# A change to a kernel

A Trainium2 kernel in Tile for eight cores. Each change is traced through the code before it is run; then its result is given, and at the end why.

## The inputs

From the reference program:

~~~python
kernel_name = 'mk_seq_preln_d1_jaxref_r4_785af5'
~~~

The reference program's inputs, by name, type and shape, before any split over the cores:

~~~text
L0_attn_x: bfloat16 [32, 512, 256]
L0_attn_Wq: bfloat16 [256, 256]
L0_attn_Wk: bfloat16 [256, 256]
L0_attn_Wv: bfloat16 [256, 256]
L0_attn_Wu: bfloat16 [256, 256]
L0_attn_bu: bfloat16 [256]
L0_ffn_W_r: bfloat16 [256, 256]
L0_ffn_W_k: bfloat16 [256, 256]
L0_ffn_W_v: bfloat16 [256, 256]
L0_ffn_mu_r: bfloat16 [256]
L0_ffn_mu_k: bfloat16 [256]
~~~

## The kernel

This version passes the check below.

~~~python
import numpy as np
from concourse import bass, mybir
BF = mybir.dt.bfloat16
F32 = mybir.dt.float32
ACT = mybir.ActivationFunctionType
ALU = mybir.AluOpType
NB = 4
T = 512
C = 256
NCORES = 8
ND = 2
RC_MAX = 1e25
RC_MIN = 1e-30
def input_shard_spec():
    return {"L0_attn_x": (("core_a", "core_b", "hbm"), None, None)}
def _np_bf16(a):
    return a.astype(mybir.dt.np(BF))
def kernel(tc, ins, outs):
    nc = tc.nc
    x_d = ins["L0_attn_x"]
    out_d = outs[0]
    half = 128
    theta = (1.0 / 10000.0 ** (np.arange(half, dtype=np.float32) / np.float32(half))).astype(np.float32)
    ang = theta[:, None] * np.arange(T, dtype=np.float32)[None, :]
    cs_np = np.stack([np.cos(ang), np.sin(ang)], axis=1).astype(np.float32)
    cs_d = nc.inline_tensor(_np_bf16(cs_np.reshape(128, 2 * T)), name="rope_cs")
    id_d = nc.inline_tensor(_np_bf16(np.eye(128, dtype=np.float32)), name="ident")
    aug_d = nc.inline_tensor(_np_bf16(np.stack([np.zeros((4, 4 * T)), np.ones((4, 4 * T))]).astype(np.float32)), name="aug")
    ET = mybir.EngineType
    from contextlib import ExitStack
    with ExitStack() as es:
        const = es.enter_context(tc.tile_pool(name="const", bufs=1))
        wk = es.enter_context(tc.tile_pool(name="wk", bufs=2))
        wk4 = es.enter_context(tc.tile_pool(name="wk4", bufs=5))
        wkp = es.enter_context(tc.tile_pool(name="wkp", bufs=10))
        ps_s = es.enter_context(tc.tile_pool(name="ps_s", bufs=3, space=bass.MemoryType.PSUM))
        ps_av = es.enter_context(tc.tile_pool(name="ps_av", bufs=1, space=bass.MemoryType.PSUM))
        ps_m = es.enter_context(tc.tile_pool(name="ps_m", bufs=1, space=bass.MemoryType.PSUM))
        every = const.tile([128, 2 * NB - 2, NCORES, 2 * C], BF, name="every")
        evl = [const.tile([128, NCORES, C + (2 if i == 2 else 0)], BF, name=f"evl{i}") for i in range(4)]
        main = es.enter_context(ExitStack())
        cc_ = main.enter_context(tc.collective(replica_groups=[list(range(8))],
                                               shared_outs=[every[:]] + [e[:] for e in evl], sems=2 * NB + 2))
        engines = {ET.PE, ET.Activation, ET.DVE, ET.Pool, ET.SP}
        main.enter_context(tc.manual_schedule(engines=engines))
        def mt(shape, dt, name):
            return ps_m.tile(shape, dt, tag="m", name=name)
        def st_(shape, dt, name):
            return ps_s.tile(shape, dt, tag="s", name=name)
        xt = [const.tile([128, 4, C], BF, name=f"x{b}") for b in range(NB)]
        ident = const.tile([128, 128], BF, name="identb")
        cs = const.tile([128, 2, T], BF, name="cs")
        def load_x(b, t0, t1, eng):
            eng.dma_start(out=xt[b][:, t0:t1, :],
                              in_=x_d[b, 128 * t0:128 * t1].rearrange("(a p) c -> p a c", p=128))
        def load_w(name, perm, eng):
            w = const.tile([128, 2, C], BF, name="w_" + name)
            src = ins[name]
            pat = "(p a) c -> p a c" if perm else "(a p) c -> p a c"
            eng.dma_start(out=w[:], in_=src[:, :].rearrange(pat, a=2))
            return w
        load_x(0, 0, 2, nc.sync)
        w_q = load_w("L0_attn_Wq", True, nc.scalar)
        load_x(0, 2, 4, nc.sync)
        nc.scalar.dma_start(out=ident[:], in_=id_d[:, :])
        nc.sync.dma_start(out=cs[:].rearrange("p a t -> p (a t)"), in_=cs_d[:, :])
        w_k = load_w("L0_attn_Wk", True, nc.scalar)
        w_v = load_w("L0_attn_Wv", False, nc.scalar)
        load_x(1, 0, 4, nc.sync)
        late = {}
        for key, name in (("r", "L0_ffn_W_r"), ("u", "L0_attn_Wu"), ("k", "L0_ffn_W_k"), ("v", "L0_ffn_W_v")):
            late[key] = load_w(name, False, nc.sync)
        mhalf = const.tile([128, 4], F32, name="mhalf")
        nc.gpsimd.memset(mhalf[:], -0.5)
        mu = const.tile([128, 2, 2], F32, name="mu")
        bu = const.tile([128, C], F32, name="bu")
        bub = const.tile([128, C], BF, name="bub")
        avg = const.tile([128, 128], BF, name="avg")
        qk = [const.tile([128, 4, 2, T], BF, name=f"qk{i}") for i in range(2)]
        va = [const.tile([128, 4, 16, 17], BF, name=f"va{i}") for i in range(2)]
        nc.vector.memset(qk[0][:].rearrange("p a b t -> p (a b t)").bitcast(F32), 0.0)
        nc.gpsimd.memset(va[0][:, :, :, 16:17], 1.0)
        def late_loads():
            for b in range(2, NB):
                load_x(b, 0, 4, nc.sync)
            nc.gpsimd.dma_start(out=mu[:, 0, :], in_=ins["L0_ffn_mu_r"][:].rearrange("(a p) -> p a", p=128))
            nc.gpsimd.dma_start(out=mu[:, 1, :], in_=ins["L0_ffn_mu_k"][:].rearrange("(a p) -> p a", p=128))
            nc.gpsimd.dma_start(out=bu[:], in_=ins["L0_attn_bu"][:].unsqueeze(0).broadcast_to([128, C]))
            nc.gpsimd.memset(qk[1][:].rearrange("p a b t -> p (a b t)").bitcast(F32), 0.0)
            nc.gpsimd.memset(va[1][:, :, :, 16:17], 1.0)
            nc.gpsimd.memset(avg[:], 1.0 / 128)
            nc.gpsimd.tensor_copy(bub[:], bu[:])
        def transpose_w(w, p):
            for cc in range(2):
                for dd in range(2):
                    nc.tensor.transpose(p[:, cc, dd * 128:(dd + 1) * 128], w[:, dd, cc * 128:(cc + 1) * 128], ident[:])
        def wt_tile(name):
            return const.tile([128, 2, C], BF, name="wt_" + name)
        ffw = {}
        def ffn_u():
            p = mt([128, 2, C], BF, "pw")
            transpose_w(late["u"], p)
            ffw["u"] = wt_tile("u")
            nc.vector.tensor_copy(ffw["u"][:], p[:])
        def ffn_plain(key):
            p = mt([128, 2, C], BF, "pw")
            transpose_w(late[key], p)
            ffw[key] = wt_tile("f" + key)
            nc.vector.tensor_copy(ffw[key][:], p[:])
        def fold_mu(key, i):
            a, bb = (w_q, w_k) if i == 0 else (w_v, late["u"])
            nc.gpsimd.tensor_tensor(out=a[:], in0=ffw[key][:], in1=mu[:, i, :].unsqueeze(2).broadcast_to([128, 2, C]), op=ALU.mult)
            nc.gpsimd.tensor_tensor(out=bb[:], in0=ffw[key][:], in1=a[:], op=ALU.subtract)
            ffw[key + "a"], ffw[key + "b"] = a, bb
        def ffn_v():
            p = mt([128, 2, C], BF, "pw")
            transpose_w(late["v"], p)
            ffw["v"] = wt_tile("v2")
            nc.vector.tensor_scalar_mul(ffw["v"][:], p[:], 0.5)
        def ln_stats(src, n):
            st = wk4.tile([128, n, 6], F32, tag=f"st{n}", name="st")
            mv = wk4.tile([128, n, 2], F32, tag=f"mv{n}", name="mv")
            rs = wk4.tile([128, n], F32, tag=f"rs{n}", name="rs")
            for i in range(n):
                nc.vector.bn_stats(out=st[:, i, :], in_=src[:, i, :])
            for i in range(n):
                nc.vector.bn_aggr(out=mv[:, i, :], in_=st[:, i, :])
            nc.vector.tensor_scalar(out=rs[:], in0=mv[:, :, 1], scalar1=1e-5, scalar2=None, op0=ALU.add)
            nc.gpsimd.tensor_tensor(out=rs[:], in0=rs[:], in1=mhalf[:, :n], op=ALU.pow)
            return mv, rs
        def ln_apply(src, n, out, mv, rs):
            for i in range(n):
                nc.vector.tensor_scalar(out=out[:, i, :], in0=src[:, i, :], scalar1=mv[:, i, 0:1],
                                        scalar2=rs[:, i:i + 1], op0=ALU.subtract, op1=ALU.mult)
        rcs = const.tile([128, 4 * NB, 2, 8, 1], F32, name="rcs")
        state = {}
        xnT = [None] * NB
        xb = [None] * NB
        def pre_stats(b, h):
            state[("mv", h)] = ln_stats(xt[b][:, 2 * h:2 * h + 2, :], 2)
        def pre_apply(b):
            xn = wk.tile([128, 4, C], BF, tag="xn", name="xn")
            state["xn"] = xn
            for h in range(2):
                ln_apply(xt[b][:, 2 * h:2 * h + 2, :], 2, xn[:, 2 * h:2 * h + 2, :], *state[("mv", h)])
        def pre_xb(b, t0):
            if t0 == 0:
                xb[b] = wk.tile([128, 4, C], F32, tag="xb", name="xb")
            for t in range(t0, t0 + 2):
                nc.gpsimd.tensor_tensor(out=xb[b][:, t, :], in0=xt[b][:, t, :], in1=bu[:], op=ALU.add)
        def pre_xnT(b):
            xn = state["xn"]
            p = mt([128, 2, T], BF, "pxt")
            for cc in range(2):
                for t in range(4):
                    nc.tensor.transpose(p[:, cc, t * 128:(t + 1) * 128], xn[:, t, cc * 128:(cc + 1) * 128], ident[:])
            xnT[b] = wk.tile([128, 2, T], BF, tag="xnT", name="xnT")
            nc.vector.tensor_copy(xnT[b][:], p[:])
        def proj(b, w_i, e, p, t0, t1):
            wt = (wt_q, wt_k)[w_i]
            wtv = wt[:].rearrange("p a (e d) -> p a e d", e=2)
            for cc in range(2):
                nc.tensor.matmul(p, lhsT=wtv[:, cc, e, :], rhs=xnT[b][:, cc, t0:t1], start=(cc == 0), stop=(cc == 1))
        def pre_proj(b, w_i, e):
            if e == 0:
                state[("tt", w_i)] = wk.tile([128, 4, T], BF, tag="ropet", name="ropet")
            p = mt([128, T], F32, "pqk")
            proj(b, w_i, e, p[:], 0, T)
            eo = wk.tile([128, T], BF, tag="eo", name="eo")
            nc.vector.tensor_copy(eo[:], p[:])
            state[("eo", w_i, e)] = eo
        def pre_cs(w_i, e, eng):
            eng.tensor_tensor(out=state[("tt", w_i)][:, 2 * e:2 * e + 2, :],
                              in0=state[("eo", w_i, e)][:].unsqueeze(1).broadcast_to([128, 2, T]), in1=cs[:], op=ALU.mult)
        def rope(b, w0, w1, eng_re, eng_im, tt, t0, t1, tag, q2=None):
            n = t1 - t0
            pool = wk if tag == "f" else const
            re = pool.tile([128, w1 - w0, n], BF, tag="re" + tag, name="re")
            im = pool.tile([128, w1 - w0, n], BF, tag="im" + tag, name="im")
            eng_re.tensor_tensor(out=re[:], in0=tt[:, :, 0, :], in1=tt[:, :, 3, :], op=ALU.subtract)
            eng_im.tensor_tensor(out=im[:], in0=tt[:, :, 1, :], in1=tt[:, :, 2, :], op=ALU.add)
            for g in range(4):
                for r, (t_, q_) in enumerate(((re, nc.sync), (im, q2 or nc.sync))):
                    q_.dma_start(out=qk[b % 2][r:128:4, g, w0:w1, t0:t1], in_=t_[32 * g:32 * g + 32, :, :])
        def pre_v(b, tp, p=None, eng=None):
            if p is None:
                p = mt([128, 2, C], F32, "pv")
            for t in range(2):
                tok = (2 * tp + t) * 128
                for cc in range(2):
                    nc.tensor.matmul(p[:, t, :], lhsT=xnT[b][:, cc, tok:tok + 128], rhs=wt_v[:, cc, :],
                                     start=(cc == 0), stop=(cc == 1))
            if eng is None:
                nc.vector.tensor_copy(va[b % 2][:, 2 * tp:2 * tp + 2, :, 0:16],
                                      p[:].rearrange("p t (h d) -> p t h d", d=16))
            else:
                nc.scalar.copy(va[b % 2][:, 2 * tp:2 * tp + 2, :, 0:16],
                               p[:].rearrange("p t (h d) -> p t h d", d=16))
        x2T = [None] * NB
        def post_at(u):
            at = state[("attn", u)]
            p = mt([128, 2, 256], BF, "pat")
            for cc in range(2):
                for t in range(2):
                    nc.tensor.transpose(p[:, cc, t * 128:(t + 1) * 128], at[:, t, cc * 128:(cc + 1) * 128], ident[:])
            atT = wk.tile([128, 2, 256], BF, tag="atT", name="atT")
            nc.vector.tensor_copy(atT[:], p[:])
            state[("atT", u)] = atT
        def post_wu(u):
            b, qh = divmod(u, 2)
            atT = state[("atT", u)]
            p2 = mt([128, 2, C], F32, "pwu")
            for t in range(2):
                for cc in range(2):
                    nc.tensor.matmul(p2[:, t, :], lhsT=atT[:, cc, t * 128:(t + 1) * 128], rhs=ffw["u"][:, cc, :],
                                     start=(cc == 0), stop=(cc == 1))
            x1 = wk.tile([128, 2, C], F32, tag="x1", name="x1")
            nc.vector.tensor_tensor(out=x1[:], in0=p2[:], in1=xb[b][:, 2 * qh:2 * qh + 2, :], op=ALU.add)
            state[("x1", u)] = x1
        def post_stats(u):
            state["mv2"] = ln_stats(state[("x1", u)], 2)
        def post_apply(u):
            x2n = wk.tile([128, 2, C], BF, tag="x2n", name="x2n")
            ln_apply(state[("x1", u)], 2, x2n, *state["mv2"])
            state["x2n"] = x2n
        def post_x2T(u):
            b, qh = divmod(u, 2)
            x2n = state["x2n"]
            p = mt([128, 2, 256], BF, "px2")
            for cc in range(2):
                for t in range(2):
                    nc.tensor.transpose(p[:, cc, t * 128:(t + 1) * 128], x2n[:, t, cc * 128:(cc + 1) * 128], ident[:])
            if qh == 0:
                x2T[b] = wk.tile([128, 2, 2 + T], BF, tag="x2T", name="x2T")
                nc.vector.memset(x2T[b][:, :, 0:2], 0.0)
            o = 2 + 256 * qh
            xx = x2T[b]
            nc.vector.tensor_copy(xx[:, :, o:o + 256], p[:])
            dx = wk.tile([128, 2, 256], BF, tag="dx", name="dx")
            xp = xx[:, :, o - 1:o + 255]
            nc.vector.tensor_tensor(out=dx[:], in0=xx[:, :, o:o + 256], in1=xp, op=ALU.subtract)
            xk = wk.tile([128, 2, 256], BF, tag="xk", name="xk")
            xr = wk.tile([128, 2, 256], BF, tag="xr", name="xr")
            state[("xk", u)], state[("xr", u)] = xk, xr
            state["dx"] = dx
        def post_mix(u, eng_r):
            b, qh = divmod(u, 2)
            o = 2 + 256 * qh
            xp, dx, xk, xr = x2T[b][:, :, o - 1:o + 255], state["dx"], state[("xk", u)], state[("xr", u)]
            for cc in range(2):
                nc.vector.scalar_tensor_tensor(out=xk[:, cc, :], in0=dx[:, cc, :], scalar=mu[:, 1, cc:cc + 1],
                                               in1=xp[:, cc, :], op0=ALU.mult, op1=ALU.add)
            if eng_r is None:
                return
            if eng_r is nc.vector:
                for cc in range(2):
                    nc.vector.scalar_tensor_tensor(out=xr[:, cc, :], in0=dx[:, cc, :], scalar=mu[:, 0, cc:cc + 1],
                                                   in1=xp[:, cc, :], op0=ALU.mult, op1=ALU.add)
                return
            nc.gpsimd.tensor_tensor(out=xr[:], in0=dx[:], in1=mu[:, 0, :].unsqueeze(2).broadcast_to([128, 2, 256]),
                                    op=ALU.mult)
            nc.gpsimd.tensor_tensor(out=xr[:], in0=xr[:], in1=xp, op=ALU.add)
        def post_k(u):
            xk = state[("xk", u)]
            p = mt([128, 2, 256], F32, "pk")
            for f in range(2):
                for cc in range(2):
                    nc.tensor.matmul(p[:, f, :], lhsT=ffw["k"][:, cc, f * 128:(f + 1) * 128],
                                     rhs=xk[:, cc, :], start=(cc == 0), stop=(cc == 1))
            ks = wk.tile([128, 2, 256], BF, tag="ks", name="ks")
            rk = wk.tile([128, 2, 256], BF, tag="rk", name="rk")
            nc.vector.tensor_scalar_max(rk[:], p[:], 0.0)
            nc.vector.tensor_tensor(out=ks[:], in0=rk[:], in1=rk[:], op=ALU.mult)
            state[("ks", u)] = ks
        def post_r(u):
            xr = state[("xr", u)]
            p2 = mt([128, 2, C], F32, "pr")
            for t in range(2):
                for cc in range(2):
                    nc.tensor.matmul(p2[:, t, :], lhsT=xr[:, cc, 128 * t:128 * t + 128], rhs=ffw["r"][:, cc, :],
                                     start=(cc == 0), stop=(cc == 1))
            state["zr"] = p2
        def post_tanh(u):
            th = wk.tile([128, 2, C], F32, tag="th", name="th")
            nc.scalar.activation(th[:], state["zr"][:], ACT.Tanh, scale=0.5)
            state[("th", u)] = th
        def post_v2(u, y_eng=nc.gpsimd):
            b, qh = divmod(u, 2)
            ks, th, x1 = state[("ks", u)], state[("th", u)], state[("x1", u)]
            p = mt([128, 2, C], F32, "pv2")
            for t in range(2):
                for f in range(2):
                    nc.tensor.matmul(p[:, t, :], lhsT=ks[:, f, t * 128:(t + 1) * 128], rhs=ffw["v"][:, f, :],
                                     start=(f == 0), stop=(f == 1))
            o = wk.tile([128, 2, C], F32, tag="o", name="o")
            nc.vector.scalar_tensor_tensor(out=o[:], in0=th[:], scalar=1.0, in1=p[:], op0=ALU.add, op1=ALU.mult)
            y = wk.tile([128, 2 * C], BF, tag="y", name="y")
            (y_eng or nc.vector).tensor_tensor(out=y[:], in0=o[:].rearrange("p a c -> p (a c)"),
                                    in1=x1[:].rearrange("p a c -> p (a c)"), op=ALU.add)
            if y_eng is None:
                return y
            cc_.remote_dma_broadcast_einops(every[:, u], y[:], remote_sem=cc_.sems[u], repeat="R p f -> S p R f")
        def store(u):
            b, qh = divmod(u, 2)
            cc_.wait_inc(cc_.sems[u], 16, acquire=[every[:, u]])
            store_rows(u)
        def store_rows(u):
            b, qh = divmod(u, 2)
            for t in range(2):
                o0 = qh * 256 + t * 128
                nc.sync.dma_start(
                    out=out_d[:, o0:o0 + 128, :].rearrange("(r b) p c -> b p r c", b=NB)[b],
                    in_=every[:, u, :, t * C:(t + 1) * C])
        NSLOT = 8 * 2 * NB
        order = [(g, kp) for g in range(4) for kp in range(2)]
        order0 = [(g, kp) for kp in range(2) for g in range(4)]
        def gk(k):
            return order0[k] if k < 8 and not state.get("redo") else order[k % 8]
        s_tiles = {}
        p_tiles = {}
        LAST = NSLOT - 16
        def split(k):
            return k >= LAST and not state.get("redo")
        def emit_S(k):
            u, i = divmod(k, 8)
            b, qh = divmod(u, 2)
            g, kp = gk(k)
            if split(k):
                sub, g = divmod(k - LAST, 4)
                q0 = sub * 128
                tl = [st_([128, 2, 4, 128], F32, "s") for _ in range(2)]
                for kc in range(4):
                    for j in range(4):
                        nc.tensor.matmul(tl[j // 2][:, j % 2, kc, :],
                                         lhsT=qk[b % 2][32 * j:32 * j + 32, g, 1, kc * 128:(kc + 1) * 128],
                                         rhs=qk[b % 2][32 * j:32 * j + 32, g, 0, q0:q0 + 128],
                                         start=(kc == 0), stop=(kc == 3), skip_group_check=True)
                s_tiles[k] = tl
                return
            tl = [st_([128, 2, 2, 256], F32, "s") for _ in range(2)]
            for kl in range(2):
                for j in range(4):
                    kc = 2 * kp + kl
                    nc.tensor.matmul(tl[j // 2][:, j % 2, kl, :],
                                     lhsT=qk[b % 2][32 * j:32 * j + 32, g, 1, kc * 128:(kc + 1) * 128],
                                     rhs=qk[b % 2][32 * j:32 * j + 32, g, 0, qh * 256:(qh + 1) * 256],
                                     start=(kl == 0), stop=(kl == 1), skip_group_check=True)
            s_tiles[k] = tl
        def emit_exp(k, h):
            p = wkp.tile([128, 2, 2, 256], BF, tag="p", name="p")
            if split(k):
                p = p[:].rearrange("p j a q -> p j (a q)").rearrange("p j (c q) -> p j c q", c=4)
                nc.scalar.activation(p, s_tiles[k][h][:], ACT.Exp, scale=0.25)
            else:
                nc.scalar.activation(p[:], s_tiles[k][h][:], ACT.Exp, scale=0.25)
            p_tiles[(k, h)] = p
        def emit_AV(k, hh):
            u, i = divmod(k, 8)
            b, qh = divmod(u, 2)
            g, kp = gk(k)
            if split(k):
                sub, g = divmod(k - LAST, 4)
                if g % 2 == 0 and hh == 0:
                    full = state["avf"] = ps_av.tile([128, 512], F32, tag="av", name="av")
                    state["av"] = full[:, 0:136].rearrange("p (h d) -> p h d", d=17)
                    if g == 0:
                        state[("attn7", sub)] = wk.tile([128, C], BF, tag="attn", name="attn7")
                av = state["av"]
                p = p_tiles.pop((k, hh))
                for jj in range(2):
                    j = 2 * hh + jj
                    for kc in range(4):
                        nc.tensor.matmul(av[:, 4 * (g % 2) + j, :], lhsT=p[:, jj, kc, :], rhs=va[b % 2][:, kc, 4 * g + j, :],
                                         start=(g % 2, j, kc) == (0, 0, 0), stop=(g % 2, j, kc) == (1, 3, 3),
                                         skip_group_check=True)
                if (g % 2, hh) == (1, 1):
                    rc = rcs[:, 2 * u + g // 2, sub % 2]
                    nc.vector.reciprocal(rc, av[:, :, 16:17])
                    hb = (g // 2) * 128
                    nc.vector.tensor_tensor(
                        out=state[("attn7", sub)][:, hb:hb + 128].rearrange("p (h d) -> p h d", d=16),
                        in0=av[:, :, 0:16], in1=rc.broadcast_to([128, 8, 16]), op=ALU.mult)
                return
            if (g % 2, kp, hh) == (0, 0, 0):
                full = state["avf"] = ps_av.tile([128, 512], F32, tag="av", name="av")
                state["av"] = full[:, 0:272].rearrange("p (t h d) -> p t h d", t=2, d=17)
                if g == 0:
                    state[("attn", u)] = wk.tile([128, 2, C], BF, tag="attn", name="attn")
            av = state["av"]
            p = p_tiles.pop((k, hh))
            for jj in range(2):
                j = 2 * hh + jj
                for kl in range(2):
                    for t in range(2):
                        first = (g % 2, kp, j, kl, t) == (0, 0, 0, 0, 0)
                        last = (g % 2, kp, j, kl, t) == (1, 1, 3, 1, 1)
                        nc.tensor.matmul(av[:, t, 4 * (g % 2) + j, :], lhsT=p[:, jj, kl, t * 128:(t + 1) * 128],
                                         rhs=va[b % 2][:, 2 * kp + kl, 4 * g + j, :], start=first, stop=last,
                                         skip_group_check=True)
            if (g % 2, kp, hh) == (1, 1, 1):
                rc = rcs[:, 2 * u + g // 2]
                nc.vector.reciprocal(rc, av[:, :, :, 16:17])
                hb = (g // 2) * 128
                nc.vector.tensor_tensor(
                    out=state[("attn", u)][:, :, hb:hb + 128].rearrange("p t (h d) -> p t h d", d=16),
                    in0=av[:, :, :, 0:16], in1=rc.broadcast_to([128, 2, 8, 16]), op=ALU.mult)
        def keep_clock(n):
            for _ in range(n):
                nc.tensor.matmul(state["avf"][:, 272:512], lhsT=ident[:], rhs=wt_q[:, 0, 0:240], start=False, stop=False,
                                 skip_group_check=True)
        av_plan = {k: [(k - 1, 0), (k - 1, 1)] for k in range(1, NSLOT + 1)}
        for k, src in ((3, ()), (4, ()), (5, (4,)), (6, (5,)), (7, (2, 3)), (8, (6, 7))):
            av_plan[k] = [(i, h) for i in src for h in range(2)]
        B7 = NB - 1
        def tt_(shape, dt, name):
            return wk.tile(shape, dt, tag=name, name=name)
        def l_at(t, ccs, eng):
            if ("atT7", t) not in state:
                state[("atT7", t)] = tt_([128, 2, 128], BF, "atT")
            p = mt([128, len(ccs), 128], BF, "pat")
            for i, cc in enumerate(ccs):
                nc.tensor.transpose(p[:, i, :], state[("attn7", t)][:, cc * 128:(cc + 1) * 128], ident[:])
            eng(state[("atT7", t)][:, ccs[0]:ccs[-1] + 1, :], p[:])
        def l_wu(t):
            p = mt([128, C], F32, "pwu")
            for cc in range(2):
                nc.tensor.matmul(p[:], lhsT=state[("atT7", t)][:, cc, :], rhs=ffw["u"][:, cc, :], start=(cc == 0), stop=(cc == 1))
            x1 = state[("x17", t)] = const.tile([128, 1, C], F32, name=f"x1q{t}")
            nc.vector.tensor_tensor(out=x1[:, 0, :], in0=p[:], in1=xb[B7][:, t, :], op=ALU.add)
        def l_stats(t):
            state[("ln7", t)] = ln_stats(state[("x17", t)], 1)
        def tail_wu(t, cc):
            if cc == 0:
                pw = state["pw7"] = st_([128, C], F32, "pwu")
                nc.tensor.matmul(pw[:], lhsT=ident[:], rhs=xt[B7][:, t, :], start=True, stop=False)
                nc.tensor.matmul(pw[:], lhsT=avg[:], rhs=bub[:], start=False, stop=False)
            nc.tensor.matmul(state["pw7"][:], lhsT=state[("atT7", t)][:, cc, :], rhs=ffw["u"][:, cc, :], start=False, stop=(cc == 1))
        def tail_stats(t):
            x1 = state[("x17", t)] = const.tile([128, 1, C], F32, name=f"x1q{t}")
            state[("ln7", t)] = ln_stats(state["pw7"][:].unsqueeze(1), 1)
            nc.scalar.copy(x1[:, 0, :], state["pw7"][:])
        def l_apply(t):
            x2n = state[("x2n7", t)] = tt_([128, 1, C], BF, "x2n")
            ln_apply(state[("x17", t)], 1, x2n, *state[("ln7", t)])
        def l_x2T(t, eng, alloc=mt):
            p = alloc([128, 2, 128], BF, "px2")
            for cc in range(2):
                nc.tensor.transpose(p[:, cc, :], state[("x2n7", t)][:, 0, cc * 128:(cc + 1) * 128], ident[:])
            ot = 2 + 128 * t
            if t == 0:
                x2T[B7] = wk.tile([128, 2, 2 + T], BF, tag="x2T", name="x2T")
                nc.vector.memset(x2T[B7][:, :, 0:2], 0.0)
            eng(x2T[B7][:, :, ot:ot + 128], p[:])
        def l_mix(t):
            ot = 2 + 128 * t
            xx = x2T[B7]
            dx = tt_([128, 2, 128], BF, "dx")
            xp = xx[:, :, ot - 1:ot + 127]
            nc.vector.tensor_tensor(out=dx[:], in0=xx[:, :, ot:ot + 128], in1=xp, op=ALU.subtract)
            xk = state[("xk7", t)] = tt_([128, 2, 128], BF, "xk")
            for cc in range(2):
                nc.vector.scalar_tensor_tensor(out=xk[:, cc, :], in0=dx[:, cc, :], scalar=mu[:, 1, cc:cc + 1],
                                               in1=xp[:, cc, :], op0=ALU.mult, op1=ALU.add)
            xr = state[("xr7", t)] = tt_([128, 2, 128], BF, "xr")
            nc.gpsimd.tensor_tensor(out=xr[:], in0=dx[:], in1=mu[:, 0, :].unsqueeze(2).broadcast_to([128, 2, 128]), op=ALU.mult)
            nc.gpsimd.tensor_tensor(out=xr[:], in0=xr[:], in1=xp, op=ALU.add)
        def l_km(t, alloc):
            p = alloc([128, C], F32, "pk7")
            for f in range(2):
                for cc in range(2):
                    nc.tensor.matmul(p[:, f * 128:(f + 1) * 128], lhsT=ffw["k"][:, cc, f * 128:(f + 1) * 128],
                                     rhs=state[("xk7", t)][:, cc, :], start=(cc == 0), stop=(cc == 1))
            rk = state[("rk7", t)] = tt_([128, 2, 128], BF, "rk")
            nc.vector.tensor_scalar_max(rk[:].rearrange("p a c -> p (a c)"), p[:], 0.0)
            l_sq(t)
        def l_rm(t, alloc):
            p = state[("zr7", t)] = alloc([128, C], F32, "pr7")
            for cc in range(2):
                nc.tensor.matmul(p[:], lhsT=state[("xr7", t)][:, cc, :], rhs=ffw["r"][:, cc, :], start=(cc == 0), stop=(cc == 1))
        def l_k(t, alloc=mt, tail=False):
            ot = 2 + 128 * t
            p = alloc([128, C], F32, "pk7")
            for f in range(2):
                for i, (w, sh) in enumerate((("ka", 0), ("kb", 1))):
                    for cc in range(2):
                        nc.tensor.matmul(p[:, f * 128:(f + 1) * 128], lhsT=ffw[w][:, cc, f * 128:(f + 1) * 128],
                                         rhs=x2T[B7][:, cc, ot - sh:ot - sh + 128], start=(i + cc == 0), stop=(i + cc == 2))
            rk = state[("rk7", t)] = tt_([128, 2, 128], BF, "rk")
            if tail:
                nc.scalar.activation(rk[:].rearrange("p a c -> p (a c)"), p[:], ACT.Relu)
            else:
                nc.vector.tensor_scalar_max(rk[:].rearrange("p a c -> p (a c)"), p[:], 0.0)
                l_sq(t)
        def l_sq(t):
            ks = state[("ks7", t)] = tt_([128, 2, 128], BF, "ks")
            nc.vector.tensor_tensor(out=ks[:], in0=state[("rk7", t)][:], in1=state[("rk7", t)][:], op=ALU.mult)
        def l_r(t, alloc=mt):
            ot = 2 + 128 * t
            p = state[("zr7", t)] = alloc([128, C], F32, "pr7")
            for i, (w, sh) in enumerate((("ra", 0), ("rb", 1))):
                for cc in range(2):
                    nc.tensor.matmul(p[:], lhsT=x2T[B7][:, cc, ot - sh:ot - sh + 128], rhs=ffw[w][:, cc, :],
                                     start=(i + cc == 0), stop=(i + cc == 2))
        def l_tanh(t):
            th = state[("th7", t)] = tt_([128, C], F32, "th")
            nc.scalar.activation(th[:], state[("zr7", t)][:], ACT.Tanh, scale=0.5)
        yl = [None] * 4
        def l_v2(t, y_eng, alloc=mt):
            l_pv(t, alloc)
            l_y(t, y_eng)
        def l_pv(t, alloc):
            pv2 = alloc([128, C], F32, "pv2")
            for f in range(2):
                nc.tensor.matmul(pv2[:], lhsT=state[("ks7", t)][:, f, :], rhs=ffw["v"][:, f, :], start=(f == 0), stop=(f == 1))
            state[("pv7", t)] = pv2
        def l_y(t, y_eng):
            pv2 = state[("pv7", t)]
            oo = tt_([128, C], F32, "o")
            nc.vector.scalar_tensor_tensor(out=oo[:], in0=state[("th7", t)][:], scalar=1.0, in1=pv2[:], op0=ALU.add, op1=ALU.mult)
            if yl[t] is None:
                yl[t] = tt_([128, C], BF, "y")
            state[("y7", t)] = y_eng.tensor_tensor(out=yl[t][:, 0:C], in0=oo[:], in1=state[("x17", t)][:, 0, :], op=ALU.add)
            cc_.remote_dma_broadcast_einops(evl[t][:], yl[t][:], remote_sem=cc_.sems[2 * NB - 2 + t], repeat="R p f -> S p R f")
        def l_store(t):
            cc_.wait_inc(cc_.sems[2 * NB - 2 + t], 16, acquire=[evl[t][:]])
            return store_last(t)
        def store_last(t):
            return nc.sync.dma_start(out=out_d[:, t * 128:(t + 1) * 128, :].rearrange("(r b) p c -> b p r c", b=NB)[B7],
                                     in_=evl[t][:, :, 0:C])
        lim = const.tile([128, 4], F32, name="lim")
        def range_limits(i0, i1, c):
            rcf = rcs[:, i0:i1].rearrange("p u t h o -> p (u t h o)")
            nc.vector.tensor_reduce(out=lim[:, c:c + 1], in_=rcf, axis=mybir.AxisListType.X, op=ALU.max)
            nc.vector.tensor_reduce(out=lim[:, c + 1:c + 2], in_=rcf, axis=mybir.AxisListType.X, op=ALU.min)
        def range_flag():
            over = tt_([128, 1], F32, "over")
            flag = tt_([128, 1], BF, "flag")
            hi = tt_([128, 1], F32, "lhi")
            lo = tt_([128, 1], F32, "llo")
            nc.vector.tensor_tensor(out=hi[:], in0=lim[:, 0:1], in1=lim[:, 2:3], op=ALU.max)
            nc.vector.tensor_tensor(out=lo[:], in0=lim[:, 1:2], in1=lim[:, 3:4], op=ALU.min)
            nc.vector.tensor_scalar(out=over[:], in0=hi[:], scalar1=RC_MAX, scalar2=None, op0=ALU.is_gt)
            nc.vector.scalar_tensor_tensor(out=flag[:], in0=lo[:], scalar=RC_MIN, in1=over[:], op0=ALU.is_lt, op1=ALU.max)
            state["flag"] = flag
        def flag_mean(eng):
            pf = ps_av.tile([128, 2], F32, tag="av", name="pflag")
            nc.tensor.matmul(pf[:, 0:1], lhsT=avg[:], rhs=state["flag"][:], start=True, stop=True)
            eng(yl[2][:, C:C + 2], pf[:, 0:1].broadcast_to([128, 2]))
        jobs = {}
        def at(k, pos, fn):
            jobs.setdefault((k, pos), []).append(fn)
        def run(k, pos):
            for f in jobs.get((k, pos), []):
                f()
        for u in range(2 * NB - 2):
            k0 = 8 * (u + 1)
            if u < 2 * NB - 3:
                v2 = (13, "b", post_v2) if u < 2 * NB - 4 else (11, "a", post_v2)
                steps = ((1, "a", post_at), (2, "a", post_wu), (2, "b", post_stats), (4, "a", post_apply), (5, "a", post_x2T),
                         (5, "b", lambda u: post_mix(u, nc.gpsimd)), (7, "a", post_k), (8, "a", post_r), (8, "t", post_tanh),
                         v2, (15, "b", store))
            else:
                steps = ((1, "a", post_at), (2, "a", post_wu), (2, "b", post_stats), (3, "b", post_apply), (5, "a", post_x2T),
                         (5, "b", lambda u: post_mix(u, nc.gpsimd)), (7, "a", post_k), (8, "a", post_r), (8, "t", post_tanh),
                         (10, "a", post_v2), (13, "b", store))
            for s_, pos, fn in steps:
                at(min(k0 + s_, NSLOT + 1), pos, lambda u=u, fn=fn: fn(u))
        at(45, "b", lambda: fold_mu("r", 0))
        at(50, "b", lambda: fold_mu("k", 1))
        cp = nc.vector.tensor_copy
        pool = nc.gpsimd
        for t, plan in enumerate((
                ((53, "a", "at"), (54, "a", "wu"), (54, "b", "ap"), (55, "b", "xT"), (55, "b", "mx"), (57, "a", "k"), (58, "a", "r"),
                 (58, "t", "th"), (60, "a", "v2"), (62, "b", "st")),
                ((57, "a", "at"), (57, "b", "wu"), (58, "b", "ap"), (59, "b", "xT"), (59, "b", "mx"), (61, "a", "k"), (62, "a", "r"),
                 (62, "t", "th"), (63, "b", "v2")),
                ((61, "a", "at"), (61, "b", "wu"), (62, "b", "ap"), (63, "a", "xT")))):
            for k, pos, what in plan:
                at(k, pos, {"at": lambda t=t: l_at(t, (0, 1), cp), "wu": lambda t=t: (l_wu(t), l_stats(t)),
                            "ap": lambda t=t: l_apply(t), "xT": lambda t=t: l_x2T(t, cp), "k": lambda t=t: l_km(t, mt), "mx": lambda t=t: l_mix(t),
                            "r": lambda t=t: l_rm(t, mt), "th": lambda t=t: l_tanh(t), "v2": lambda t=t: l_v2(t, pool),
                            "st": lambda t=t: l_store(t)}[what])
        at(57, "b", lambda: range_limits(0, 4 * NB - 4, 0))
        at(63, "b", lambda: l_at(3, (0,), nc.scalar.copy))
        at(1, "b", late_loads)
        at(2, "a", ffn_v)
        at(3, "a", lambda: ffn_plain("r"))
        at(7, "a", ffn_u)
        at(8, "a", lambda: ffn_plain("k"))
        at(7, "b", lambda: pre_xb(0, 0))
        at(8, "b", lambda: pre_xb(0, 2))
        for b in range(1, NB):
            k0 = 16 * (b - 1)
            d = 1 if b == 1 else 0
            at(k0 + 2 if b == 1 else k0 - 2, "b", lambda b=b: pre_stats(b, 0))
            at(k0 + 2 if b == 1 else k0, "b", lambda b=b: pre_stats(b, 1))
            at(k0 + 3 if b == 1 else k0 + 1, "b", lambda b=b: pre_apply(b))
            at(k0 + 3 + d, "a", lambda b=b: pre_xnT(b))
            for s_, pos, w_i, e, eng in ((4 + d, "a", 1, 0, nc.gpsimd), (6, "a", 1, 1, nc.gpsimd),
                                         (9, "b", 0, 0, nc.gpsimd), (11, "a", 0, 1, nc.vector)):
                at(k0 + s_, pos, lambda b=b, w_i=w_i, e=e: pre_proj(b, w_i, e))
                at(k0 + s_, "b", lambda w_i=w_i, e=e, eng=eng: pre_cs(w_i, e, eng))
            at(k0 + 7, "b", lambda b=b: rope(b, 1, 2, nc.gpsimd, nc.gpsimd, state[("tt", 1)][:].unsqueeze(1), 0, T, "f"))
            at(k0 + 11, "b", lambda b=b: rope(b, 0, 1, nc.gpsimd, nc.gpsimd, state[("tt", 0)][:].unsqueeze(1), 0, T, "f"))
            at(k0 + 12, "a", lambda b=b: pre_v(b, 0))
            at(k0 + 14, "a", lambda b=b: pre_v(b, 1))
            at(k0 + 15, "b", lambda b=b: pre_xb(b, 0))
            at(k0 + 17, "b", lambda b=b: pre_xb(b, 2))
        pq = st_([128, 2, C], BF, "pwq")
        transpose_w(w_q, pq)
        wt_q = wt_tile("q")
        nc.scalar.copy(wt_q[:], pq[:])
        pk_ = st_([128, 2, C], BF, "pwk")
        transpose_w(w_k, pk_)
        wt_k = wt_tile("k")
        nc.scalar.copy(wt_k[:], pk_[:])
        wt_v = wt_tile("v")
        xnT[0] = wk.tile([128, 2, T], BF, tag="xnT", name="xnT")
        xn0 = wk.tile([128, 4, C], BF, tag="xn", name="xn")
        mvs = [ln_stats(xt[0][:, 2 * h:2 * h + 2, :], 2) for h in range(2)]
        def half_xnT(h):
            ln_apply(xt[0][:, 2 * h:2 * h + 2, :], 2, xn0[:, 2 * h:2 * h + 2, :], *mvs[h])
            p = mt([128, 2, 256], BF, "pxt")
            for cc in range(2):
                for t in range(2):
                    nc.tensor.transpose(p[:, cc, t * 128:(t + 1) * 128], xn0[:, 2 * h + t, cc * 128:(cc + 1) * 128], ident[:])
            nc.vector.tensor_copy(xnT[0][:, :, 256 * h:256 * h + 256], p[:])
        def half_proj(h, w_i, alloc, tt, via_act=True):
            for e in range(2):
                pp = alloc[e]([128, 256], F32, "pqk")
                proj(0, w_i, e, pp[:], 256 * h, 256 * h + 256)
                src = pp
                if via_act:
                    src = wk.tile([128, 256], BF, tag="eoh", name="eoh")
                    nc.scalar.copy(src[:], pp[:])
                nc.vector.tensor_tensor(out=tt[:, 2 * e:2 * e + 2, :], in0=src[:].unsqueeze(1).broadcast_to([128, 2, 256]),
                                        in1=cs[:, :, 256 * h:256 * h + 256], op=ALU.mult)
        def second_half(w_i, alloc, via_act, q2=None):
            tt = wk.tile([128, 1, 4, 256], BF, tag="ropet", name="tth1")
            half_proj(1, w_i, alloc, tt[:, 0], via_act)
            rope(0, w_i, w_i + 1, nc.vector, nc.vector, tt, 256, 512, "h1", q2=q2)
        half_xnT(0)
        tt0 = wk.tile([128, 2, 4, 256], BF, tag="ropet", name="tth0")
        half_proj(0, 0, (st_, st_), tt0[:, 0])
        half_proj(0, 1, (st_, st_), tt0[:, 1])
        rope(0, 0, 2, nc.vector, nc.vector, tt0, 0, 256, "h0", q2=nc.gpsimd)
        half_xnT(1)
        pv = st_([128, 2, C], BF, "pwv")
        transpose_w(w_v, pv)
        nc.scalar.copy(wt_v[:], pv[:])
        second_half(1, (st_, mt), True, q2=nc.gpsimd)
        emit_S(0)
        emit_exp(0, 0)
        emit_exp(0, 1)
        pre_v(0, 0)
        at(0, "b", lambda: pre_v(0, 1))
        at(1, "a", lambda: second_half(0, (mt, mt), False))
        for k in range(NSLOT + 2):
            if k + 1 < NSLOT:
                emit_S(k + 1)
                emit_exp(k + 1, 0)
            run(k, "a")
            for w in av_plan.get(k, ()):
                emit_AV(*w)
                if w[1] == 0 and k >= 44:
                    keep_clock(ND)
            run(k, "b")
            run(k, "t")
            if k + 1 < NSLOT:
                emit_exp(k + 1, 1)
        yl[2] = tt_([128, C + 2], BF, "y")
        def av_(shape, dt, name):
            return ps_av.tile(shape, dt, tag="av", name=name)
        tail_wu(3, 0)
        l_k(2, st_, True)
        l_at(3, (1,), cp)
        l_sq(2)
        tail_wu(3, 1)
        tail_stats(3)
        range_limits(4 * NB - 4, 4 * NB, 2)
        l_r(2, st_)
        l_tanh(2)
        range_flag()
        flag_mean(nc.scalar.copy)
        l_pv(2, st_)
        l_apply(3)
        l_x2T(3, cp)
        l_y(2, pool)
        l_k(3, st_, True)
        l_r(3, st_)
        l_tanh(3)
        l_sq(3)
        l_v2(3, nc.vector)
        l_store(1)
        st2 = l_store(2)
        tc.add_manual_dep(st2.ins, state[("y7", 3)].ins.name,
                          mybir.DependencyInfo(mybir.DependencyClass.Sync, mybir.DependencyReason.DATA),
                          reason="the last broadcast takes the DMA engines first")
        l_store(3)
        unsafe = tt_([1, 1], F32, "unsafe")
        unsafe_i = tt_([1, 1], mybir.dt.int32, "unsafe_i")
        nc.vector.tensor_reduce(out=unsafe[:], in_=evl[2][0:1, :, C], axis=mybir.AxisListType.X, op=ALU.max)
        nc.vector.tensor_scalar(out=unsafe_i[:], in0=unsafe[:], scalar1=128.0, scalar2=None, op0=ALU.mult)
        main.close()
        redo_rv = nc.values_load(unsafe_i[0:1, 0:1], engines=[ET.PE, ET.Activation, ET.DVE, ET.Pool, ET.SP],
                                 min_val=0, max_val=NCORES * 128)
        with tc.If(redo_rv > 0):
            with ExitStack() as slow:
                cc2 = slow.enter_context(tc.collective(replica_groups=[list(range(8))],
                                                       shared_outs=[every[:]] + [e[:] for e in evl], sems=1))
                slow.enter_context(tc.manual_schedule(engines=engines))
                state["redo"] = True
                for b in range(NB):
                    q = qk[b % 2]
                    pre_stats(b, 0)
                    pre_stats(b, 1)
                    pre_apply(b)
                    pre_xnT(b)
                    for w_i in (1, 0):
                        for e in range(2):
                            pre_proj(b, w_i, e)
                            pre_cs(w_i, e, nc.vector)
                        rope(b, w_i, w_i + 1, nc.vector, nc.vector, state[("tt", w_i)][:].unsqueeze(1), 0, T, "f")
                    pre_v(b, 0)
                    pre_v(b, 1)
                    pre_xb(b, 0)
                    pre_xb(b, 2)
                    aug = [aug_d[i].rearrange("p (g t) -> p g t", g=4) for i in range(2)]
                    nc.sync.dma_start(out=q[2:128:32, :, 1, :], in_=aug[0])
                    mx = wk.tile([128, 4, 4, 4], F32, tag="mx", name="mx")
                    for t in range(4):
                        for g in range(4):
                            for j in range(4):
                                p = mt([128, T], F32, "pmx")
                                nc.tensor.matmul(p[:], lhsT=q[32 * j:32 * j + 32, g, 0, t * 128:(t + 1) * 128],
                                                 rhs=q[32 * j:32 * j + 32, g, 1, :], start=True, stop=True)
                                nc.vector.tensor_reduce(out=mx[:, t, g, j:j + 1], in_=p[:], axis=mybir.AxisListType.X,
                                                        op=ALU.max)
                    nm = wk.tile([128, 64], BF, tag="nm", name="nm")
                    nc.vector.tensor_scalar_mul(nm[:], mx[:].rearrange("p t g j -> p (t g j)"), -1.0)
                    pn = mt([64, 128], BF, "pnm")
                    nc.tensor.transpose(pn[:], nm[:], ident[:])
                    nmT = wk.tile([64, 128], BF, tag="nmT", name="nmT")
                    nc.vector.tensor_copy(nmT[:], pn[:])
                    for t in range(4):
                        for g in range(4):
                            nc.sync.dma_start(out=q[2:128:32, g, 0, t * 128:(t + 1) * 128],
                                              in_=nmT[16 * t + 4 * g:16 * t + 4 * g + 4, :])
                    nc.sync.dma_start(out=q[2:128:32, :, 1, :], in_=aug[1])
                    for u in (2 * b, 2 * b + 1):
                        for k in range(8 * u, 8 * u + 8):
                            emit_S(k)
                            for h in range(2):
                                emit_exp(k, h)
                            for h in range(2):
                                emit_AV(k, h)
                        post_at(u)
                        post_wu(u)
                        post_stats(u)
                        post_apply(u)
                        post_x2T(u)
                        post_mix(u, nc.vector)
                        post_k(u)
                        post_r(u)
                        post_tanh(u)
                        yy = post_v2(u, None)
                        if u < 2 * NB - 2:
                            cc2.remote_dma_broadcast_einops(every[:, u], yy[:], remote_sem=cc2.sems[0], repeat="R p f -> S p R f")
                        else:
                            for t in range(2):
                                e = evl[2 * (u % 2) + t]
                                w = e.shape[2]
                                yt = wk.tile([128, w], BF, tag="y", name="yl")
                                if w > C:
                                    nc.vector.memset(yt[:], 0.0)
                                nc.vector.tensor_copy(yt[:, 0:C], yy[:, t * C:(t + 1) * C])
                                cc2.remote_dma_broadcast_einops(e[:], yt[:], remote_sem=cc2.sems[0], repeat="R p f -> S p R f")
                cc2.wait_inc(cc2.sems[0], 16 * (2 * NB + 2), acquire=[every[:]] + [e[:] for e in evl])
                for u in range(2 * NB - 2):
                    store_rows(u)
                for t in range(4):
                    store_last(t)
~~~

## The check

Each version is built for the chip and then run in the instruction-level simulator with its race detector on. The run must end, and the outputs must be finite and agree with the reference within bounds. A version can fail by a data race, a semaphore race, a deadlock, NaN or inf, wrong values, a read of memory that it has not written, or a refusal by the build. The simulator fills memory that was never written with NaN and refuses most reads of bytes that still belong to an earlier tile. Tile gives a tile its slot at its first write; tiles of one tag take their slots in the order in which the code first writes them, while other ready work may be reordered; a deadlock over slots is found when the kernel is built.

## Change 1, to the kernel above

~~~diff
--- before.py
+++ after.py
@@ -570,15 +570,15 @@
         cp = nc.vector.tensor_copy
         pool = nc.gpsimd
         for t, plan in enumerate((
-                ((53, "a", "at"), (54, "a", "wu"), (54, "b", "ap"), (55, "b", "xT"), (55, "b", "mx"), (57, "a", "k"), (58, "a", "r"),
-                 (58, "t", "th"), (60, "a", "v2"), (62, "b", "st")),
-                ((57, "a", "at"), (57, "b", "wu"), (58, "b", "ap"), (59, "b", "xT"), (59, "b", "mx"), (61, "a", "k"), (62, "a", "r"),
-                 (62, "t", "th"), (63, "b", "v2")),
-                ((61, "a", "at"), (61, "b", "wu"), (62, "b", "ap"), (63, "a", "xT")))):
+                ((53, "b", "at"), (54, "b", "wu"), (55, "b", "ap"), (57, "b", "xT"), (57, "b", "mx"), (59, "a", "k"), (60, "a", "r"),
+                 (60, "t", "th"), (62, "a", "v2"), (65, "b", "st")),
+                ((57, "a", "at"), (58, "b", "wu"), (59, "b", "ap"), (61, "b", "xT"), (61, "b", "mx"), (63, "a", "k"), (63, "b", "r"),
+                 (63, "t", "th")),
+                ((61, "a", "at"), (62, "b", "wu")))):
             for k, pos, what in plan:
                 at(k, pos, {"at": lambda t=t: l_at(t, (0, 1), cp), "wu": lambda t=t: (l_wu(t), l_stats(t)),
-                            "ap": lambda t=t: l_apply(t), "xT": lambda t=t: l_x2T(t, cp), "k": lambda t=t: l_km(t, mt), "mx": lambda t=t: l_mix(t),
-                            "r": lambda t=t: l_rm(t, mt), "th": lambda t=t: l_tanh(t), "v2": lambda t=t: l_v2(t, pool),
+                            "ap": lambda t=t: l_apply(t), "xT": lambda t=t: l_x2T(t, cp), "k": lambda t=t: l_km(t, mt if t == 0 else st_), "mx": lambda t=t: l_mix(t),
+                            "r": lambda t=t: l_rm(t, mt if t == 0 else st_), "th": lambda t=t: l_tanh(t), "v2": lambda t=t: l_v2(t, pool),
                             "st": lambda t=t: l_store(t)}[what])
         at(57, "b", lambda: range_limits(0, 4 * NB - 4, 0))
         at(63, "b", lambda: l_at(3, (0,), nc.scalar.copy))
@@ -662,7 +662,7 @@
             run(k, "a")
             for w in av_plan.get(k, ()):
                 emit_AV(*w)
-                if w[1] == 0 and k >= 44:
+                if w[1] == 0 and 44 <= k < 64:
                     keep_clock(ND)
             run(k, "b")
             run(k, "t")
@@ -672,22 +672,25 @@
         def av_(shape, dt, name):
             return ps_av.tile(shape, dt, tag="av", name=name)
         tail_wu(3, 0)
-        l_k(2, st_, True)
         l_at(3, (1,), cp)
-        l_sq(2)
+        l_apply(2)
         tail_wu(3, 1)
         tail_stats(3)
+        l_x2T(2, nc.scalar.copy, st_)
+        l_v2(1, pool, av_)
         range_limits(4 * NB - 4, 4 * NB, 2)
-        l_r(2, st_)
+        l_k(2, st_, True)
+        l_sq(2)
+        range_flag()
+        l_r(2)
         l_tanh(2)
-        range_flag()
+        l_apply(3)
+        l_pv(2, st_)
+        l_x2T(3, cp, av_)
+        l_y(2, pool)
         flag_mean(nc.scalar.copy)
-        l_pv(2, st_)
-        l_apply(3)
-        l_x2T(3, cp)
-        l_y(2, pool)
         l_k(3, st_, True)
-        l_r(3, st_)
+        l_r(3)
         l_tanh(3)
         l_sq(3)
         l_v2(3, nc.vector)
~~~

### Trace

1. The diff, hunk by hunk.
- Plans for t = 0, 1, 2: steps move later. `l_v2(1)` leaves the loop, as do `l_apply(2)` and `l_x2T(2)`. `l_km` and `l_rm` of t = 1 take PSUM tag "s" (3 slots) instead of "m" (1 slot). `l_store(0)` moves to k = 65.
- `keep_clock`: now only for 44 <= k < 64. It touches the "av" bank, columns 272:512.
- Tail: `l_apply(2)`, `l_x2T(2, nc.scalar.copy, st_)` and `l_v2(1, pool, av_)` are added. `l_k(2)` and `l_sq(2)` move down. `l_r(2)` and `l_r(3)` use tag "m", and `l_x2T(3)` uses tag "av". `flag_mean` moves from before `l_pv(2)` to after `l_y(2, pool)`. This touches tag "y" (2 slots), `yl[2]`, `evl[2]` and semaphore index 2 * NB - 2 + 2 = 8.

2. Are the attention rows ready at the new loop positions? Sub-block 0 is k = 48 to 51, and its last AV runs at iteration 52; `l_at(0)` is at 53 "b". Sub-block 1 ends with the AV of k = 55 at iteration 56, and `l_at(1)` is at 57 "a". Sub-block 2 ends at iteration 60, and `l_at(2)` is at 61 "a". `l_at(3, (0,))` at 63 "b" needs columns 0:128 of attn7(3), written after the AV of k = 61 at iteration 62. All of them follow their writers.

3. Does the chain for t = 0 and 1 stay in order? For t = 0: wu 54, apply 55, x2T and mix 57, km 59, rm and tanh 60, v2 62. For t = 1: wu 58, apply 59, x2T and mix 61, km 63 "a", rm 63 "b", tanh 63 "t". `l_mix(1)` reads `x2T[B7]` from column 129 (ot = 130), written by `l_x2T(0)` at 57. `l_x2T(0)` also makes the tile and its zero columns. The store of t = 0 at 65 "b" is reached because the loop runs to k = 65. Each read has an earlier writer.

4. Can the three "s" slots lock? At k = 62 `emit_S(63)` takes two, and `emit_exp(63, 0)` and `emit_exp(63, 1)` read both before k = 63. At k = 63 no more S tiles are made, so pk7(1) and pr7(1) rotate in; their readers are the Vector maximum and `l_tanh(1)`. In the tail pw7 is held from `tail_wu(3, 0)` to the `nc.scalar.copy` in `tail_stats(3)`. No other "s" tile is first written between them, since `l_at(3, (1,))` uses "m" and `l_apply(2)` uses none. After that come px2(2), pk7(2), pv2(2) and pk7(3), each read by a line that does not depend on a later "s" tile. There is no cycle here.

5. Tag "av" has one slot. Does `l_v2(1, pool, av_)` take it while the attention tile is in use? The last AV is at k = 64, `av_plan[64]`, followed by its reciprocal and multiply. `keep_clock` is now cut at k < 64, so no later matmul writes `state["avf"]`. Then pv2(1), px2(3) and pflag follow one another. pv2(1) is read in `l_y(1)`, px2(3) by `cp`, pflag by `nc.scalar.copy`, each issued before the next tile's first write. This closes.

6. Tag "m" with `l_r(2)`: zr7(2) is read by the very next `l_tanh(2)`. `l_r(3)` is likewise followed by `l_tanh(3)`, and then `l_v2(3, nc.vector)` takes "m". Nothing else in "m" comes between.

7. SBUF rings of two: ks7(1) and th7(1) are read by `l_v2(1, ...)`, placed before `l_k(2)`, `l_sq(2)` and `l_tanh(2)`. ks7(0) and th7(0) are read by `l_v2(0)` at 62. x2n7(2) is first written in `l_apply(2)`, when x2n7(0) was read at 57. x2n7(3) follows `l_x2T(1)` at 61. `l_apply(2)` reads x17(2) and ln7(2), from 62 "b". `l_k(2)` and `l_r(2)` read columns 258 to 385 of `x2T[B7]` and one column back, 257, written by `l_x2T(2)` and `l_x2T(1)`. No gap.

8. `range_flag` still comes after `range_limits(4 * NB - 4, 4 * NB, 2)`, and both `lim` pairs are written by then. `state["flag"]` is set before `flag_mean` reads it.

9. Now the moved `flag_mean`. Who writes `yl[2][:, C:C + 2]` before it is read? The tile is `yl[2] = tt_([128, C + 2], BF, "y")`, 258 columns. `l_y(2, pool)` finds it not None, so it writes only `yl[t][:, 0:C]`, columns 0 to 255. In the same call it then issues `cc_.remote_dma_broadcast_einops(evl[t][:], yl[t][:], ...)`, and `evl[2]` has C + 2 columns. The source is the whole tile, columns 256 and 257 included. The only line of the fast path that writes those two columns is `eng(yl[2][:, C:C + 2], ...)` in `flag_mean`, which now comes after `l_y(2, pool)`.

10. Could the scheduler move the copy ahead of the broadcast? Dependencies follow the order in which the code traces accesses. The broadcast reads columns 256 and 257 first and the Scalar copy writes them later, so the tracked order is write-after-read: the copy must wait for the broadcast. A writer that is traced later cannot become the source of an earlier read. So the broadcast sends whatever the slot holds.

11. What does the slot hold there? Tag "y" is first written in this order: u = 0 to 5, yl[0], yl[1], yl[2], because `l_v2(1, ...)` precedes `l_y(2, pool)`. With two slots in turn, u = 4, yl[0] and yl[2] share one. The tile of u = 4 is 512 bf16 columns, 1024 bytes. yl[0] writes 512 bytes, and yl[2] 512 of its 516. Bytes 512 to 515 are last written by u = 4, an earlier tile. So they are not NaN-filled fresh memory, but bytes that still belong to another tile, and the simulator refuses such a read. If the other slot were given, u = 5 would have left its bytes there, with the same result.

12. Is anything met earlier? Steps 2 to 8 found no build cycle, no unwritten operand and no unordered access. A wrong flag would also reach `evl[2][0:1, :, C]` and the redo branch, but only after the refused read. `l_store(2)` and the manual dependency are unchanged.

13. Weighing: the broadcast of `yl[2][:]` in `l_y(2, pool)` reads two columns whose writer, `flag_mean`, is traced after it, on every schedule. The forecast is a refused read of another tile's bytes. A false redo decision is only a later consequence.

Verdict before the run: it reads memory that it has not written, or goes out of bounds (chance of passing: 3 in 100).

### Result

The version read memory that it had not written, or went out of bounds.

~~~text
concourse.bass_interp.WorkerFailure: Worker process crashed during simulation: 1 (exit code 1), 2 (exit code 1), 3 (exit code 1), 4 (exit code 1), 5 (exit code 1), 6 (exit code 1), 7 (exit code 1), 8 (exit code 1)
Worker 1 raised RuntimeError: Attempt to read data for sbuf tensor y_3368 (id: 381) accessed memory that's potentially conflicting with
- y_2673 (line 297, id: 312)
(The other workers' errors are in this exception's `raised`, and on stderr.)
~~~

## Trying a fix

Steps 9 to 11 found this fault: y_3368 is `yl[2]`, broadcast before `flag_mean` writes its last two columns, and y_2673 (line 297) is likely the y of u = 4. The flag must precede the send; swapping two lines supplies that and keeps the new schedule.

~~~diff
--- before.py
+++ after.py
@@ -688,6 +688,6 @@
         l_pv(2, st_)
         l_x2T(3, cp, av_)
+        flag_mean(nc.scalar.copy)
         l_y(2, pool)
-        flag_mean(nc.scalar.copy)
         l_k(3, st_, True)
         l_r(3)
~~~

With the flag columns written first, the broadcast waits for both writers and reads all 258 columns from its own tile. The order in tag "av" stays pv2(1), px2(3), pflag, each with a reader that needs no later tile. The first write of `yl[2]` moves to the Scalar copy, still after `yl[1]`, and waits for the broadcast of `yl[0]`. No cycle follows. A second fault hidden behind the first read is the remaining risk, and it looks small. Chance of passing: 90 in 100.

The patched version passed the check.

The run confirms that the swap ends the refused read and that nothing else in the change fails the check; the patched version was not run on a chip. It cures the fault: both columns now have their writer before the send. It gives up the change's place for `flag_mean`, so the send of `yl[2]` again waits for the flag's matmul and Scalar copy. Directly before `l_x2T(3, cp, av_)` would also precede the send.

## Why change 1 failed

The deciding rule comes from the code and the check's statement: for a broadcast like this one, with `repeat=`, every byte sent needs a writer traced before the send, because a writer traced later is ordered behind the read. Before the change `flag_mean` stood before `l_pv(2, st_)`, and so before the send in `l_y`.

A chip would be harmed too (not run): `unsafe` is the maximum of `evl[2][0:1, :, C]`, so old activations, not the range flag, would choose the redo branch.

The trace in hindsight. Steps 9 to 11 decided it and hold: the two unwritten columns, the order of tracing, and the slot shared with u = 4. Recounting the ring, the byte counts and the "s", "m" and "av" turns gives the same numbers. Step 5 reaches a true end by a wrong reason: the cut at `k < 64` is not what keeps `keep_clock` off the slot, since at k = 64 it would stand before `emit_AV(63, 1)`, and so before the first write of pv2(1). The message gives no column numbers, so the tile of u = 4 rests on the ring count. The pass of the patched version, which keeps every other line of the change, bears out steps 2 to 8 in the simulator. The wrong flag of step 12 is a consequence that the patched version does not have.

To carry over. When a reordering moves a small write into the extra columns of a tile that is sent whole, check that the write is still traced before the send, and find which earlier tile of that tag last wrote those bytes.
